# A change to a kernel

A Trainium2 kernel in raw Bass for eight cores. Each change is traced through the code before it is run; then its result is given, and at the end why.

## The inputs

From the reference program:

~~~python
kernel_name = 'mk_cond_resid_d2_seqx_r2_c8b920'
_drawn_inputs = setup_inputs
def setup_inputs(seed: int=0):
    np.random.seed(seed)
    _w = jnp.asarray
    def _rec_inputs():
        import jax
        import jax.numpy as jnp
        _rk = jax.random.key(seed)
        x = 7.22e-05 + 1 * jax.random.normal(jax.random.fold_in(_rk, 1), (8, 512, 1024), jnp.float32)
        _lenS = 512 - jax.random.randint(jax.random.fold_in(_rk, 7), (8,), 0, max(1, 512 // 4) + 1, jnp.int32)
        _lenS2 = 512 - jax.random.randint(jax.random.fold_in(_rk, 8), (8,), 0, max(1, 512 // 4) + 1, jnp.int32)
        cond_2048 = jax.random.bernoulli(jax.random.fold_in(_rk, 11), 0.5063, (8, 1024)).astype(jnp.float32)
        return (x, cond_2048)
    x, cond_2048 = _rec_inputs()
    def _L0_cond_setup():
        import jax, jax.numpy as jnp
        import numpy as np
        NH = 8
        NEG = -1e+30
        key = jax.random.key(seed)
        k1, k2, k3, k4 = jax.random.split(key, 4)
        B, D, T = (4, 512, 1024)
        x = jax.random.normal(k1, (B, D, T), dtype=jnp.float32)
        mask = jax.random.randint(k2, (B, T), 0, 2).astype(jnp.float32)
        lim = float(np.sqrt(6.0 / (D + D)))
        Wq = jax.random.uniform(k3, (D, D), dtype=jnp.float32, minval=-lim, maxval=lim)
        Wo = jax.random.uniform(k4, (D, D), dtype=jnp.float32, minval=-lim, maxval=lim)
        return {'x': x, 'mask': mask, 'Wq': Wq, 'Wo': Wo}
    _L0_cond_all = _L0_cond_setup()
    _L0_cond_in = {k: v for k, v in _L0_cond_all.items() if k in ('Wq', 'Wo')}
    del _L0_cond_all
    def _L1_cond_setup():
        import jax, jax.numpy as jnp
        import numpy as np
        key = jax.random.key(seed)
        k1, k2 = jax.random.split(key)
        B, T, C, K = (4, 2048, 1024, 4)
        x = jax.random.normal(k1, (B, T, C), dtype=jnp.float32)
        w = jax.random.normal(k2, (K, 1, C), dtype=jnp.float32) * 0.1
        return {'x': x, 'w': w}
    _L1_cond_all = _L1_cond_setup()
    _L1_cond_in = {k: v for k, v in _L1_cond_all.items() if k in ()}
    del _L1_cond_all
    return {'x': x, 'cond_2048': cond_2048, 'L0_cond_Wq': _L0_cond_in['Wq'], 'L0_cond_Wo': _L0_cond_in['Wo']}
def setup_inputs(seed=0):
    import zlib
    import numpy as np
    out = dict(_drawn_inputs(seed))
    spreads = {}
    factors = {}
    for name, (base, spread) in spreads.items():
        noise = np.random.default_rng([zlib.crc32(name.encode()), seed]).standard_normal(out[name].shape)
        drawn = base * np.exp(spread * noise) if base else spread * noise
        out[name] = jnp.asarray(drawn.astype(out[name].dtype))
    for name, factor in factors.items():
        out[name] = (out[name] * factor).astype(out[name].dtype)
    return out
~~~

## The kernel

This version passes the check below. Parts that the changes do not touch are left out, as marked.

~~~python
from contextlib import ExitStack
import concourse.bass as bass
from concourse import mybir
F32, F32R, F16, I32 = mybir.dt.float32, mybir.dt.float32r, mybir.dt.float16, mybir.dt.int32
ALU, ACT, AX = mybir.AluOpType, mybir.ActivationFunctionType, mybir.AxisListType
CORES, D, T, HEADS, TAPS = 8, 512, 1024, 8, 8
P = 128
DK = D // HEADS
DC = D // P
PAIRS = HEADS // 2
TT = T // P
SCALE = DK ** -0.5
NEG = -1e30
PAD = TAPS - 1
ROW = PAD + D + TAPS
BANK = 512
SHORT = 576
NT, UNITS = 5, 2 * PAIRS
WIDE, HALF = NT * P, SHORT // 2
BATCHES = (0, 1), (2, 3), (4,)
VALUE_TILES = (0, 1, 2), (3, 4)
PROBS = 6
X_PAIR, O_BANK, N_BANK = 4, 6, 7
PIECES = 4 * (((1, 1, 1), (1, 1, 1), (0, 0)),) + 2 * (((1, 0, 1), (1, 0, 1), (0, 0)),) + \
# ... lines 25 to 40 stand in the diff
MEAN_BANK = 6
LAG = 2
DEN_STEP = 2
SHIFT_SPOT = 1, 1
FULL_CONV_STEPS = (2,) * 8
PRODUCT_BUFFERS = 3
FULL_VECTOR_SPOTS = (PAIRS + 1, 0, 1), (PAIRS + 2, 0, 0), (PAIRS + 2, 4, 1)
S0, S1, X0, X1, O, N = SLOTS = range(6)
class Memory:
    pass
class Plan:
    def __init__(self, blocks):
        self.half, self.blocks = T // 2, blocks
        self.nt, self.wide = TT, T
        self.nq = max(b - a for a, b in blocks)
        self.units = [(qb, p) for qb in range(len(blocks)) for p in range(PAIRS)]
        self.n_p, self.n_s = 3, 2
        nt, units = self.nt, range(len(self.units))
        self.use, self.count, self.turn = {}, [0] * len(SLOTS), 0
        for i in range(nt):
            self._add(("T", i), (S0, S1, X0, X1)[i % 4])
        for key in self.opening():
            if key[0] == "M":
                self._add(key, (S0, S1)[self.pieces(key[1]).index(key[2]) % 2])
            elif key[0] != "MQ":
                self._add(key)
        self.beside = self._beside()
        self.steps = [(u, i) for u in units for i in range(nt)]
        for u in units:
            for i in range(nt):
                self._add(("S", u, i), (S0, S1)[(u * nt + i) % 2])
                for key in self.side(u, i):
                    self._add(key)
            self._add(("O", u), O)
        for n, j in enumerate(self.late_tiles()):
            self._add(("W", j), (S0, S1, X0)[n % 3])
        self._add(("DEN", units[-1]))
        self._add(("RB", units[-1]))
        self.conv_vector = self.early_tiles() + self.late_tiles()
        self.conv_ops = [(j, what) for j in self.conv_vector for what in ["add"] + list(range(TAPS))]
        self.conv_index = {op: n for n, op in enumerate(self.conv_ops)}
        self.conv_by, n = {}, 0
        for u in units:
            for i in range(nt):
                for key in self.side(u, i):
                    if key[0] == "W" and key[1] in self.conv_vector and key[3] == PAIRS:
                        n = max(n, self.conv_index[key[1], "add"] + 1)
                limit = min(m for m, (_, what) in enumerate(self.conv_ops) if what == "add" and m >= n)
                n = self.conv_by[u, i] = min(n + FULL_CONV_STEPS[u], limit)
        self.extras = list(range(nt))
    def _add(self, key, slot=None):
        if key[0] in ("DEN", "RB", "MB"):
            slot = N
        elif slot is None:
            slot = (X0, X1)[self.turn % 2]
            self.turn += 1
        if key[0] == "W":
            key = key[:2]
        self.use[key] = (slot, self.count[slot])
        self.count[slot] += 1
# ... lines 101 to 110 left out
    def opening(self):
        maxima, following = ([("M", u, piece) for piece in self.pieces(u)] for u in range(2))
        part = len(following) // 3
        n = len(maxima) // 2
        return ([("Q", 0, 0), ("Q", 0, 1)] + maxima[:2] + [("Q", 1, 0)] + maxima[2:n + 1]
                + maxima[n + 1:] + [("Q", 1, 1), ("V", 0, 0), ("V", 0, 1), ("SH", 0, 0), ("SH", 0, 1),
                                    ("Q", 2, 0)] + following[:part] + [("MQ",), ("V", 1, 0)]
                + following[part:2 * part] + [("MB",), ("Q", 2, 1), ("V", 1, 1)] + following[2 * part:])
    def _beside(self):
        nt, units = self.nt, range(len(self.units))
        beside = {(u, i, late): [] for u in units for i in range(nt) for late in range(2)}
        for u in units[1:]:
            beside[u, DEN_STEP, 1].append(("DEN", u - 1))
            beside[u, DEN_STEP + 1, 1].append(("RB", u - 1))
        for u in units[1:]:
            pieces, spots = self.pieces(u), self.maxima_spots(u)
            for n, piece in enumerate(pieces if u > 1 else []):
                beside[spots[n * len(spots) // len(pieces)]].append(("M", u, piece))
            for hh in range(2):
                beside[(u - 1, *SHIFT_SPOT)].append(("SH", u, hh))
        for a in range(2):
            for p in range(2, PAIRS):
                beside[p - 2, nt - 2 + a, 0].append(("V", p, a))
            beside[0, nt - 2 + a, 0].append(("Q", PAIRS - 1, a))
        for j, spot in zip(self.early_tiles(), FULL_VECTOR_SPOTS):
            beside[spot].append(("W", j, 0, PAIRS))
# ... lines 137 to 139 left out
        before = [(at - 1, nt - 1, 1)] if at > 0 else []
# ... lines 141 to 159 left out
    def summed(self, u, i):
# ... lines 161 to 167 left out
    def conv_end(self, j):
        return self.conv_index[j, TAPS - 1] + 1
# ... lines 170 to 180 left out
def gather(nc, pool, m, group):
    for j in range(*GROUPS[group]):
        nc.gpsimd.indirect_dma_start(m.xg[:, j, PAD:ROW], None, m.x_rows,
# ... lines 184 to 207 left out
def setup_pool(nc, pool, m):
# ... lines 209 to 218 left out
    nc.gpsimd.memset(m.ones[:], 1.0)
    nc.gpsimd.memset(m.xg[:, :, 0:PAD], 0.0).then_inc(m.shapes_ready, 1)
# ... lines 221 to 233 left out
def mean_values(nc, pe, m):
    pe.wait_ge(m.rows_summed, TT - 1)
    pe.wait_ge(m.shapes_ready, 3)
    for c in range(DC):
        last = nc.tensor.matmul(m.mean_sums[:, c:c + 1], m.mean_row[:, c * P:(c + 1) * P], m.ones[:, 0:1],
# ... lines 239 to 246 left out
def idle_products(nc, m, count):
    for n in range(count):
        nc.tensor.matmul(m.banks[O_BANK][:, :], m.ones_h[:], m.order_h[:, 0:BANK], start=True, stop=True)
def setup_tensor(nc, pe, m):
    pos = m.banks[7][:, 0:TT + 1]
# ... lines 252 to 255 left out
        last = nc.tensor.matmul(pos[:, j + 1:TT + 1], m.ones_h[:], m.mask_wide[:, j:j + 1].to_broadcast([P, TT - j]),
                                start=False, stop=True, skip_group_check=True)
    last.then_inc(m.counted, 1)
    pe.wait_ge(m.tokens_ready, 1)
    for group in range(len(GROUPS) - 1):
        if group > 1:
            pe.wait_ge(m.indices, group - 1)
        search(nc, pe, m, group, m.banks[FOUND_BANKS[group]])
# ... lines 264 to 273 left out
def setup_vector(nc, dve, m, r):
    pos = m.banks[7]
# ... lines 276 to 288 left out
    for hh in range(2):
        last = nc.vector.memset(f32(r.pick[hh * DK:hh * DK + 1, :]), 1.0)
# ... lines 291 to 312 left out
    take_indices(nc, dve, m, 0, m.banks[FOUND_BANKS[0]]).then_inc(m.indices, 1)
    for group in range(1, len(GROUPS) - 1):
        choose(nc, dve, m, group)
        take_indices(nc, dve, m, group, m.banks[FOUND_BANKS[group]]).then_inc(m.indices, 1)
def sum_rows(nc, pool, m, tiles):
    for j in tiles:
# ... lines 319 to 321 left out
        if j:
            total = m.xg[:, 0, PAD:PAD + D] if j == 1 else m.mean_row[:]
            nc.gpsimd.tensor_tensor(m.mean_row[:], total, m.xg[:, j, PAD:PAD + D], ALU.add).then_inc(m.rows_summed, 1)
def low_of_wo(nc, pool, m):
    pool.wait_ge(m.wo_high, 1)
    for c in range(DC):
        last = nc.gpsimd.tensor_tensor(m.wo_lo[:, c, :], m.wo_t[:, c, :], f32(m.wo_hi[:, c, :]), ALU.subtract)
# ... lines 329 to 334 left out
def path_memory(nc, plan):
    r = Memory()
    nq = plan.nq
    with ExitStack() as ctx:
# ... lines 339 to 341 left out
        r.q_parts = sb("q_parts", [P, PAIRS, 2, T], F32R)
        r.shift, r.ones_r = sb("shift", [P, 2, BANK], F32R), sb("ones_r", [P, P], F32R)
        r.v = sb("v", [P, PAIRS, T])
        r.prob = sb("prob", [P, plan.n_p, 2, nq])
        r.prob_sum = sb("prob_sum", [P, plan.n_s, 2, nq])
        r.recip = sb("recip", [P, TT])
        r.raw = sb("raw", [P, 2, nq])
# ... lines 349 to 351 left out
def tensor_program(nc, pe, m, r, plan):
    nt, half = plan.nt, plan.half
    last_unit = len(plan.units) - 1
    def claim(key):
        wait(pe, m.free[plan.slot(key)], plan.before(key))
        return m.psum[plan.slot(key)]
# ... lines 358 to 361 left out
    def transpose_rows(i):
        claim(("T", i))
# ... lines 364 to 366 left out
        for c in range(DC):
            last = nc.tensor.matmul(s[:, c * P:(c + 1) * P], m.xg[:, i, PAD + c * P:PAD + (c + 1) * P],
                                    m.diag[:, i, :], start=True, stop=True)
        filled(last, ("T", i))
    def project(p, a):
        q = claim(("Q", p, a))
# ... lines 373 to 386 left out
    def values(p, a):
        v = claim(("V", p, a))
        projected(p)
        for n, i in enumerate(plan.value_tiles(a)):
            for part in (1, 0):
                last = nc.tensor.matmul(v[:, n * P:(n + 1) * P], r.q_parts[:, p, part, i * P:(i + 1) * P],
                                        m.ident_r[:], start=part == 1, stop=part == 0)
        filled(last, ("V", p, a))
    def maxima(u, piece):
        p, (i, a, heads) = plan.units[u][1], piece
        s = claim(("M", u, piece))
        pe.wait_ge(m.q_high, 2 * (p + 1))
        for hh in heads:
            rows = slice(hh * DK, (hh + 1) * DK)
            high = r.q_parts[rows, p, 1, :]
# ... lines 402 to 404 left out
    def shift(u, hh):
        s = claim(("SH", u, hh))
# ... lines 407 to 413 left out
    def scores(u, i):
# ... lines 415 to 420 left out
        s = claim(("S", u, i))
        keys, queries = slice(i * P, (i + 1) * P), slice(q0, q1)
        for n in range(4):
            for hh in range(2):
                rows = slice(hh * DK, (hh + 1) * DK)
                low, high = r.q_parts[rows, p, 0, :], r.q_parts[rows, p, 1, :]
                w, x = ((high[:, keys], high[:, queries]), (low[:, keys], high[:, queries]),
                        (high[:, keys], low[:, queries]),
                        (r.ones_r[rows, :], r.shift[rows, u % 2, 0:q1 - q0]))[n]
                last = nc.tensor.matmul(s[:, hh, 0:q1 - q0], w, x, start=n == 0, stop=n == 3)
        filled(last, ("S", u, i))
    def context(u, i):
        qb, p = plan.units[u]
        nq = plan.blocks[qb][1] - plan.blocks[qb][0]
# ... lines 435 to 441 left out
        for hh in range(2):
            last = nc.tensor.matmul(m.psum[O][hh * DK:(hh + 1) * DK, 0:nq],
                                    r.v[:, p, i * P + hh * DK:i * P + (hh + 1) * DK],
                                    r.prob[:, (u * nt + i) % plan.n_p, hh, 0:nq], start=i == 0, stop=i == nt - 1)
        last.then_inc(m.contexts, 1)
    def denominators(u):
        s = claim(("DEN", u))
        pe.wait_ge(m.summed, plan.summed(u, nt - 1))
        n = len(plan.tiles(u))
        for t in range(2 * n):
            hh, i = divmod(t, n)
            last = nc.tensor.matmul(s[:, t:t + 1], r.prob_sum[:, u % plan.n_s, hh, i * P:(i + 1) * P],
                                    m.ones[:, 0:1], start=True, stop=True)
        filled(last, ("DEN", u))
    def spread(u):
        nq = plan.width(u)
        s = claim(("RB", u))
        pe.wait_ge(m.free[N], plan.after(("DEN", u)))
        n = len(plan.tiles(u))
        for i in range(n):
            cols = min(P, nq - i * P)
            for hh in range(2):
                last = nc.tensor.matmul(s[hh * DK:(hh + 1) * DK, i * P:i * P + cols],
                                        r.recip[:, hh * n + i:hh * n + i + 1].to_broadcast([P, DK]),
                                        m.ident[:, 0:cols], start=True, stop=True)
        filled(last, ("RB", u))
    def output_rows(j, pairs):
        if pairs[0] == 0:
            claim(("W", j))
        w = bank(("W", j))
        for c in pairs:
            for n, (ct, wo) in enumerate(((r.xt_hi, m.wo_hi), (r.xt_lo, m.wo_hi), (r.xt_hi, m.wo_lo))):
                last = nc.tensor.matmul(w, ct[:, c, j * P:(j + 1) * P], wo[:, c, :],
                                        start=c == 0 and n == 0, stop=c == PAIRS - 1 and n == 2)
        if pairs[-1] == PAIRS - 1:
            filled(last, ("W", j))
    def mean_row():
        s = claim(("MB",))
        pe.wait_ge(m.mean_taken, 1)
        pe.wait_ge(m.wo_high, 1)
        pe.wait_ge(m.wo_low, 1)
        for c in range(DC):
            for n, (mean, wo) in enumerate(((m.mean_hi, m.wo_hi), (m.mean_lo, m.wo_hi), (m.mean_hi, m.wo_lo))):
# ... lines 485 to 487 left out
    def work(key):
# ... lines 489 to 504 left out
        elif key[0] == "W":
            if key[1] == 0:
                pe.wait_ge(m.ctx_low, PAIRS)
                pe.wait_ge(m.wo_high, 1)
# ... lines 509 to 511 left out
    search(nc, pe, m, len(GROUPS) - 1, m.banks[FOUND_BANKS[-1]])
# ... lines 513 to 520 left out
    for u in range(len(plan.units)):
        for i in range(nt):
# ... lines 523 to 525 left out
            behind.append((u, i))
# ... lines 527 to 535 left out
    for n, j in enumerate(late):
        if n < 3:
            output_rows(j, range(PAIRS - 1))
# ... lines 539 to 541 left out
    for n, j in enumerate(late):
        output_rows(j, range(PAIRS - 1 if n < 3 else 0, PAIRS))
def scalar_program(nc, act, m, r, plan):
# ... lines 545 to 563 left out
    def shift(u, hh):
        s = ready(("SH", u, hh))
        row, n = hh * DK, len(plan.tiles(u)) * P
# ... lines 567 to 570 left out
    def probabilities(u, i):
        qb = plan.units[u][0]
        nq = plan.blocks[qb][1] - plan.blocks[qb][0]
        s = ready(("S", u, i))
        step = u * nt + i
        if step >= plan.n_p:
            act.wait_ge(m.contexts, step - plan.n_p + 1)
            act.wait_ge(m.summed, plan.summed(*divmod(step - plan.n_p, nt)))
        drained(nc.scalar.activation(r.prob[:, step % plan.n_p, :, 0:nq], s[:, :, 0:nq], ACT.Exp,
                                     bias=m.tail[:, i:i + 1], scale=SCALE), ("S", u, i))
    def raw_context(u):
        qb = plan.units[u][0]
        nq = plan.blocks[qb][1] - plan.blocks[qb][0]
        act.wait_ge(m.contexts, plan.contexts(u, nt - 1))
        wait(act, m.ctx_low, u - 1)
        nc.scalar.activation(r.raw[:, u % 2, 0:nq], m.psum[O][:, 0:nq], ACT.Copy).then_inc(m.free[O], 1)
# ... lines 587 to 623 left out
    nc.scalar.activation(m.wo_hi[:], m.wo_t[:], ACT.Copy).then_inc(m.wo_high, 1)
# ... lines 625 to 639 left out
def vector_program(nc, dve, m, r, plan):
# ... lines 641 to 685 left out
    def normalise(u):
        nq = plan.width(u)
        s = ready(("RB", u))
        dve.wait_ge(m.free[O], plan.after(("O", u)))
        raw = r.raw[:, u % 2, 0:nq]
        drained(nc.vector.tensor_tensor(raw, raw, s[:, 0:nq], ALU.mult), ("RB", u))
# ... lines 692 to 697 left out
    def add_attended(j):
        x, w = m.xg[:, j, PAD:PAD + D], first_bank(ready(("W", j)))
        dve.wait_ge(m.extra_added, j + 1)
        drained(nc.vector.scalar_tensor_tensor(x, w, m.valid[:, j:j + 1], x, ALU.mult, ALU.add), ("W", j))
    def conv_step(j, what):
        n = plan.conv_index[j, what]
        x, y = m.xg[:, j, PAD:PAD + D], m.y[:, j, :]
# ... lines 705 to 707 left out
        elif what == 0:
            dve.wait_ge(m.free[plan.slot(("W", j))], plan.after(("W", j)))
# ... lines 710 to 712 left out
        else:
            tap = what - 1
            ins = nc.vector.scalar_tensor_tensor(y, m.xg[:, j, tap:tap + D],
                                                 m.xg[:, j, PAD + D + tap:PAD + D + tap + 1], y,
# ... lines 717 to 721 left out
    def conv_to(count):
        for j, what in plan.conv_ops[next_conv[0]:count]:
            conv_step(j, what)
        next_conv[0] = max(next_conv[0], count)
    def work(key):
# ... lines 727 to 736 left out
        elif key[0] == "W" and key[3] == PAIRS:
            conv_to(plan.conv_index[key[1], "add"] + 1)
# ... lines 739 to 741 left out
    take_indices(nc, dve, m, len(GROUPS) - 1, m.banks[FOUND_BANKS[-1]]).then_inc(m.indices, 1)
# ... lines 743 to 752 left out
    for u in range(len(plan.units)):
        for i in range(nt):
# ... lines 755 to 758 left out
            conv_to(plan.conv_by[u, i])
# ... lines 760 to 762 left out
    conv_to(len(plan.conv_ops))
def gpsimd_program(nc, pool, m, r, plan):
# ... lines 765 to 772 left out
    def add_extra(i):
        pool.wait_ge(m.extra_made, i + 1)
        to = m.xg[:, i, PAD:PAD + D]
# ... lines 776 to 785 left out
    for u, (qb, _) in enumerate(plan.units):
        nq = plan.blocks[qb][1] - plan.blocks[qb][0]
        total = r.prob_sum[:, u % plan.n_s, :, 0:nq]
        for i in range(1, nt):
            step = u * nt + i
            if i == 1:
# ... lines 792 to 794 left out
                first = r.prob[:, (step - 1) % plan.n_p, :, 0:nq]
            else:
                pool.wait_ge(m.summed, plan.summed(u, i) - 1)
                first = total
            pool.wait_ge(m.free[plan.slot(("S", u, i))], plan.after(("S", u, i)))
            nc.gpsimd.tensor_tensor(total, first, r.prob[:, step % plan.n_p, :, 0:nq], ALU.add).then_inc(m.summed, 1)
# ... lines 801 to 806 left out
def tiles_of(u):
    return (0, 1, 2) if u < PAIRS else (3, 4)
def queries_of(u):
    return (0, 3 * P) if u < PAIRS else (3 * P, SHORT)
# ... lines 811 to 814 left out
class Order:
    def __init__(self):
        self.index, self.banks, self.prior = {}, {}, {}
# ... lines 818 to 821 left out
                   (("Q", 1, 1), 6), (("M", 0, 1, 1), X_PAIR), (("M", 0, 2, 1), 2),
                   (("V", 0, 0), 1), (("V", 0, 1), N_BANK), (("SH", 0), 0),
                   (("M", 1, 0, 0), X_PAIR), (("M", 1, 1, 0), 2)]
        side = {(0, 0): [(("Q", 2, 0), N_BANK), (("Q", 2, 1), 4)],
                (0, 1): [(("Q", 3, 0), N_BANK), (("Q", 3, 1), 4)],
                (0, 2): [(("F",), N_BANK)],
                (1, 0): [(("MEAN",), N_BANK), (("V", 1, 0), 4), (("V", 1, 1), 5)],
                (2, 0): [(("V", 2, 0), N_BANK), (("V", 2, 1), 4), (("MB",), 5)],
                (3, 0): [(("V", 3, 0), N_BANK), (("V", 3, 1), 4)],
                (5, 1): [(("W", 0), 4)],
# ... lines 832 to 839 stand in the diff
        for key, bank in opening:
            self._add(key, bank)
        pieces = [("M", u, i, a) for u in range(1, UNITS) for a in range(2) for i in tiles_of(u)]
        pieces = [key for key in pieces if key not in self.opening]
        self.side, self.pieces = {}, {}
        for u in range(UNITS):
            for b, steps in enumerate(BATCHES):
                self.pieces[u, b] = []
                for spot, count in enumerate(PIECES[u][b]):
                    self.pieces[u, b].append(pieces[:count])
                    pieces = pieces[count:]
                self.side[u, b] = [key for key, _ in side.get((u, b), [])]
                for spot, here in enumerate(self.pieces[u, b]):
                    for key in here:
                        self._add(key, X_PAIR)
                    if spot < len(steps):
                        self._add(("S", u, steps[spot]), 2 * ((u * NT + steps[spot]) % 2))
                for key, bank in side.get((u, b), []):
                    self._add(key, bank)
                for v, i in contexts_at(u, b):
                    if i == 0:
                        self._add(("O", v), O_BANK)
# ... lines 862 to 867 stand in the diff
            return
        banks = (bank, bank + 1) if key[0] in ("S", "M") else (bank,)
        self.index[key] = self.counts.get(key[0], 0)
        self.counts[key[0]] = self.index[key] + 1
        self.banks[key] = banks
        self.prior[key] = sorted({self.holder[n] for n in banks if n in self.holder})
        self.holder.update({n: key for n in banks})
    def done(self, key):
        return self.index[key] + 1
# ... lines 877 to 880 left out
    def closing(self, u, b):
        here = self.maxima(u, b)
        return [v for v in range(1, UNITS) if self.last_piece(v) in here]
def summed_to(u, i):
    return u * (NT - 1) + max(i, 1)
def short_memory(nc, m):
    r = Memory()
    with ExitStack() as ctx:
# ... lines 889 to 891 left out
        r.q_parts = sb("q_parts", [P, PAIRS, 2, WIDE], F32R)
        r.v = sb("v", [P, PAIRS, WIDE])
        r.prob = sb("prob", [P, PROBS, 2, 3 * P])
        r.prob_sum = sb("prob_sum", [P, 2, 2, 3 * P])
        r.raw = m.x_by_channel[:, DC - 1, 0:2 * 3 * P].rearrange("p (n q) -> p n q", n=2)
        r.product = m.x_by_channel[:, 0:2, :].rearrange("p c t -> p (c t)")[:, 0:PRODUCTS * D].rearrange(
            "p (n d) -> p n d", d=D)
# ... lines 899 to 903 left out
        r.tap_diag = [sb("tap_diag", [P, TAPS, P], F32R)]
    return r
def late_memory(nc, m, r):
    with ExitStack() as ctx:
        def sb(name, shape, dt=F32):
            return ctx.enter_context(nc.sbuf_tensor(f"{name}_late", shape, dt))
        r.rows_hi = [sb(f"rows_hi{n}", [P, PAD + D], F32R) for n in range(len(TENSOR_TILES))]
        r.rows_lo = [sb(f"rows_lo{n}", [P, PAD + D], F32R) for n in range(len(TENSOR_TILES))]
        r.tap_diag += [sb(f"tap_diag{n}", [P, TAPS, P], F32R) for n in range(1, len(TENSOR_TILES))]
def short_tensor(nc, pe, m, r, order):
    def claim(key):
        for k in order.prior[key]:
            pe.wait_ge(m.taken[k[0]], order.done(k))
        return m.banks[order.banks[key][0]]
    def claim_pair(key):
        claim(key)
        return m.pairs[order.banks[key][0] // 2]
    def taken(key):
        pe.wait_ge(m.taken[key[0]], order.done(key))
    def made(ins, key):
        ins.then_inc(m.made[key[0]], 1)
    def transpose_rows(i):
        s = claim(("T", i))
        pe.wait_ge(m.rows_in[i], 16)
        pe.wait_ge(m.diag_ready, i + 1)
        for c in range(DC):
            last = nc.tensor.matmul(s[:, c * P:(c + 1) * P], m.xg[:, i, PAD + c * P:PAD + (c + 1) * P],
                                    m.diag[:, i, :], start=True, stop=True)
        made(last, ("T", i))
    def project(p, a):
        q = claim(("Q", p, a))
        if p == 0:
            taken(("T", 2 if a == 0 else NT - 1))
            pe.wait_ge(m.indices, len(GROUPS) - 1)
        cols = slice(a * HALF, (a + 1) * HALF)
        for n, (w, xt) in enumerate(((m.wq_hi, r.xt_hi), (m.wq_hi, r.xt_lo), (m.wq_lo, r.xt_hi))):
# ... lines 940 to 944 left out
        made(last, ("Q", p, a))
    def values(p, a):
        v = claim(("V", p, a))
        taken(("Q", p, 1))
        pe.wait_ge(m.ident_ready, 1)
        for n, i in enumerate(VALUE_TILES[a]):
            for part in (1, 0):
                last = nc.tensor.matmul(v[:, n * P:(n + 1) * P], r.q_parts[:, p, part, i * P:(i + 1) * P],
                                        m.ident_r[:], start=part == 1, stop=part == 0)
        made(last, ("V", p, a))
    def maxima(u, i, a):
        p = u % PAIRS
        s = claim_pair(("M", u, i, a))
        pe.wait_ge(m.q_high, order.done(("Q", p, 0 if a == 0 and (i + 1) * P <= HALF else 1)))
        pe.wait_ge(m.blanked, 3)
        for hh in range(2):
            high = r.q_parts[hh * DK:(hh + 1) * DK, p, 1, :]
            last = nc.tensor.matmul(s[:, hh, 0:HALF], high[:, i * P:(i + 1) * P], high[:, a * HALF:(a + 1) * HALF],
                                    start=True, stop=True)
        made(last, ("M", u, i, a))
    def shift(u):
        s = claim(("SH", u))
# ... lines 967 to 971 left out
        made(last, ("SH", u))
    def scores(u, i):
        p, (q0, q1) = u % PAIRS, queries_of(u)
# ... lines 975 to 979 left out
        for n in range(4):
            for hh in range(2):
                rows = slice(hh * DK, (hh + 1) * DK)
                low, high = r.q_parts[rows, p, 0, :], r.q_parts[rows, p, 1, :]
                w, x = ((high[:, keys], high[:, queries]), (high[:, keys], low[:, queries]),
                        (low[:, keys], high[:, queries]), (r.pick[rows, :], r.shift[rows, u % 2, 0:q1 - q0]))[n]
                last = nc.tensor.matmul(s[:, hh, 0:q1 - q0], w, x, start=n == 0, stop=n == 3)
        made(last, ("S", u, i))
    def context(u, i):
        p, (q0, q1) = u % PAIRS, queries_of(u)
        if i == 0:
            claim(("O", u))
            if u < PAIRS:
                taken(("V", p, 1))
        taken(("S", u, i))
        for hh in range(2):
            last = nc.tensor.matmul(m.banks[O_BANK][hh * DK:(hh + 1) * DK, 0:q1 - q0],
                                    r.v[:, p, i * P + hh * DK:i * P + (hh + 1) * DK],
                                    r.prob[:, (u * NT + i) % PROBS, hh, 0:q1 - q0], start=i == 0, stop=i == NT - 1)
        last.then_inc(m.contexts, 1)
# ... lines 1000 to 1009 stand in the diff
            claim(("W", j))
            pe.wait_ge(m.wo_high, DC)
            pe.wait_ge(m.wo_low, DC)
        pe.wait_ge(m.ctx_low, PAIRS if j < 3 else PAIRS + pairs[-1] + 1)
        w = m.banks[order.banks["W", j][0]]
        for p in pairs:
            for n, (ct, wo) in enumerate(((r.xt_hi, m.wo_hi), (r.xt_lo, m.wo_hi), (r.xt_hi, m.wo_lo))):
                last = nc.tensor.matmul(w, ct[:, p, j * P:(j + 1) * P], wo[:, p, :],
# ... lines 1018 to 1034 stand in the diff
        for c in range(DC):
            last = nc.tensor.matmul(s, r.xbar[:, c:c + 1].to_broadcast([P, P]), m.wq_t[:, c, :],
                                    start=c == 0, stop=c == DC - 1)
        made(last, ("MEAN",))
    def mean_row():
        s = claim(("MB",))
        pe.wait_ge(m.taken["MEAN"], 1)
        for c in range(DC):
            last = nc.tensor.matmul(s[:, c * P:(c + 1) * P], r.attended_mean[:, c:c + 1].to_broadcast([P, P]),
                                    m.ident[:], start=True, stop=True)
        made(last, ("MB",))
    def work(key):
# ... lines 1047 to 1060 left out
        elif key[0] == "W":
            output_rows(key[1], range(PAIRS) if key[1] < 3 else range(2))
        elif key[0] == "C":
            convolve(key[1])
        elif key[0] == "F":
            search(nc, pe, m, len(GROUPS) - 1, claim(key))
    idle_products(nc, m, WARM[-1])
    for key in order.opening:
        work(key)
    for u in range(UNITS):
        for b, steps in enumerate(BATCHES):
            for spot, here in enumerate(order.pieces[u, b]):
                for key in here:
                    work(key)
                if spot < len(steps):
                    scores(u, steps[spot])
            for key in order.side[u, b]:
                work(key)
            for step in contexts_at(u, b):
                context(*step)
            if b == 1 and u:
                denominators(u - 1)
    for i in BATCHES[-1]:
        context(UNITS - 1, i)
# ... lines 1085 to 1092 stand in the diff
    def made(key):
        act.wait_ge(m.made[key[0]], order.done(key))
        return m.banks[order.banks[key][0]]
    def taken(ins, key):
        ins.then_inc(m.taken[key[0]], 1)
    def high_of_rows(i):
        s = made(("T", i))
        nc.scalar.activation(r.xt_hi[:, :, i * P:(i + 1) * P], s.rearrange("p (c n) -> p c n", c=DC),
                             ACT.Copy).then_inc(m.t_high, 1)
    def high_of_projection(p, a):
        s = made(("Q", p, a))
        nc.scalar.activation(r.q_parts[:, p, 1, a * HALF:(a + 1) * HALF], s[:, 0:HALF],
                             ACT.Copy).then_inc(m.q_high, 1)
    def copy_values(p, a):
        s, tiles = made(("V", p, a)), VALUE_TILES[a]
        taken(nc.scalar.activation(r.v[:, p, tiles[0] * P:(tiles[-1] + 1) * P], s[:, 0:len(tiles) * P], ACT.Copy),
              ("V", p, a))
    def shift(u):
        s, n = made(("SH", u)), len(tiles_of(u)) * P
        if u > 1:
            act.wait_ge(m.made["S"], order.done(("S", u - 2, NT - 1)))
        taken(nc.scalar.activation(r.shift[:, u % 2, 0:n], s[:, 0:n], ACT.Copy), ("SH", u))
    def probabilities(u, i):
        nq, step = queries_of(u)[1] - queries_of(u)[0], u * NT + i
        act.wait_ge(m.made["S"], order.done(("S", u, i)))
        s = m.pairs[order.banks["S", u, i][0] // 2]
        if step >= PROBS:
            act.wait_ge(m.contexts, step - PROBS + 1)
            act.wait_ge(m.summed, summed_to(*divmod(step - PROBS, NT)))
        taken(nc.scalar.activation(r.prob[:, step % PROBS, :, 0:nq], s[:, :, 0:nq], ACT.Exp,
                                   bias=m.tail[:, i:i + 1], scale=SCALE), ("S", u, i))
    def raw_context(u):
        nq = queries_of(u)[1] - queries_of(u)[0]
        act.wait_ge(m.contexts, (u + 1) * NT)
        wait(act, m.ctx_low, u - 1)
        taken(nc.scalar.activation(r.raw[:, u % 2, 0:nq], m.banks[O_BANK][:, 0:nq], ACT.Copy), ("O", u))
    def high_of_context(u):
        q0, q1 = queries_of(u)
        act.wait_ge(m.normalised, u + 1)
        nc.scalar.activation(r.xt_hi[:, u % PAIRS, q0:q1], m.banks[N_BANK][:, 0:q1 - q0],
# ... lines 1133 to 1138 left out
    def high_of_wo(c):
        act.wait_ge(m.wo_in, 16)
        nc.scalar.activation(m.wo_hi[:, c, :], m.wo_t[:, c, :], ACT.Copy).then_inc(m.wo_high, 1)
    def mean_row():
        s = made(("MB",))
        taken(nc.scalar.activation(m.mean_row[:], s, ACT.Copy), ("MB",))
    def spread_tap(turn, tap):
        j = TENSOR_TILES[turn]
        act.wait_ge(m.taps_ready, 1)
        factor = m.xg[:, j, PAD + D + tap:PAD + D + tap + 1] if tap < PAD else m.last_tap[:, j:j + 1]
        nc.scalar.activation(r.tap_diag[turn][:, tap, :], m.ident[:], ACT.Copy,
                             scale=factor).then_inc(m.taps_spread, 1)
    def high_of_attended(j):
        act.wait_ge(m.taken["W"], order.done(("W", j)))
        nc.scalar.activation(r.rows_hi[TENSOR_TILES.index(j)][:], m.xg[:, j, 0:PAD + D],
                             ACT.Copy).then_inc(m.rows_high, 1)
    def product(n):
        j, tap = MADE[n]
        if n == 0:
            act.wait_ge(m.taps_ready, 1)
        if n >= PRODUCTS:
            act.wait_ge(m.extra_added, EXTRAS.index(MADE[n - PRODUCTS]) + 1)
        rows, factor = ((m.mean_row[:], m.invalid[:, j:j + 1]) if tap is None else
                        (m.xg[:, j, tap:tap + D], m.xg[:, j, PAD + D + tap:PAD + D + tap + 1]))
        nc.scalar.activation(r.product[:, n % PRODUCTS, :], rows, ACT.Copy, scale=factor).then_inc(m.extra_made, 1)
    def last_product(j):
        act.wait_ge(m.extra_added, EXTRAS.index((j, None)) + 1)
        nc.scalar.activation(m.y[:, j, :], m.xg[:, j, PAD:PAD + D], ACT.Copy,
# ... lines 1167 to 1173 left out
    def copy_convolved(j):
        s = made(("C", j))
        taken(nc.scalar.activation(m.y[:, j, :], s, ACT.Copy), ("C", j))
    def work(key):
# ... lines 1178 to 1187 left out
        elif key[0] == "C":
            copy_convolved(key[1])
    for i in range(NT):
        high_of_rows(i)
    for key in order.opening:
        work(key)
    for u in range(UNITS):
        for b, steps in enumerate(BATCHES):
            for i in steps:
                probabilities(u, i)
            for key in order.side[u, b]:
                work(key)
            if b == 0 and u:
                raw_context(u - 1)
            if b == 2 and u:
                high_of_context(u - 1)
            if u == 0 and b < 2:
                channel_means(b)
            if u < DC and b == 2:
                high_of_wo(u)
            products_to(MADE_BY[u][b])
            for turn, at in enumerate(SPREAD_AT):
                if u == at:
                    for tap in range(TAPS * b // 3, TAPS * (b + 1) // 3):
                        spread_tap(turn, tap)
# ... lines 1213 to 1218 stand in the diff
    def made(key):
        dve.wait_ge(m.made[key[0]], order.done(key))
        return m.banks[order.banks[key][0]]
    def taken(ins, key):
        ins.then_inc(m.taken[key[0]], 1)
    def low_of_rows(i):
        s = made(("T", i))
        dve.wait_ge(m.t_high, i + 1)
        cols = slice(i * P, (i + 1) * P)
        taken(nc.vector.tensor_tensor(r.xt_lo[:, :, cols], s.rearrange("p (c n) -> p c n", c=DC),
                                      f32(r.xt_hi[:, :, cols]), ALU.subtract), ("T", i))
    def low_of_projection(p, a):
        s = made(("Q", p, a))
        dve.wait_ge(m.q_high, order.done(("Q", p, a)))
        low, high = (r.q_parts[:, p, n, a * HALF:(a + 1) * HALF] for n in range(2))
        taken(nc.vector.tensor_tensor(low, s[:, 0:HALF], f32(high), ALU.subtract), ("Q", p, a))
    def mean_through_wo(chunks):
        values = made(("MEAN",))
# ... lines 1237 to 1243 left out
    def maxima(u, i, a):
        made(("M", u, i, a))
        s = m.pairs[order.banks["M", u, i, a][0] // 2]
        taken(nc.vector.tensor_reduce(r.neg_max[:, u % 2, a, :, i - tiles_of(u)[0]], s[:, :, 0:HALF], AX.X,
                                      ALU.max, negate=True), ("M", u, i, a))
    def combine(u):
        n = len(tiles_of(u))
        dve.wait_ge(m.taken["M"], order.done(order.last_piece(u)))
        if u > 1:
            dve.wait_ge(m.made["SH"], order.done(("SH", u - 2)))
# ... lines 1254 to 1258 left out
    def normalise(u):
        nq = queries_of(u)[1] - queries_of(u)[0]
        s = made(("DEN", u))
        rows = s[:, 0:nq]
        nc.vector.reciprocal(rows, rows).then_inc(m.inverted, 1)
        dve.wait_ge(m.taken["O"], order.done(("O", u)))
        dve.wait_ge(m.inverted, u + 1)
        nc.vector.tensor_tensor(rows, r.raw[:, u % 2, 0:nq], rows, ALU.mult).then_inc(m.normalised, 1)
    def low_of_context(u):
        q0, q1 = queries_of(u)
        dve.wait_ge(m.ctx_high, u + 1)
        nc.vector.tensor_tensor(r.xt_lo[:, u % PAIRS, q0:q1], m.banks[N_BANK][:, 0:q1 - q0],
                                f32(r.xt_hi[:, u % PAIRS, q0:q1]), ALU.subtract).then_inc(m.ctx_low, 1)
    def add_attended(j):
        x, w = m.xg[:, j, PAD:PAD + D], made(("W", j))
        dve.wait_ge(m.extra_added, EXTRAS.index((j, None)) + 1)
        taken(nc.vector.scalar_tensor_tensor(x, w, m.valid[:, j:j + 1], x, ALU.mult, ALU.add), ("W", j))
    def low_of_attended(j):
        turn = TENSOR_TILES.index(j)
        dve.wait_ge(m.taken["W"], order.done(("W", j)))
        dve.wait_ge(m.rows_high, turn + 1)
        nc.vector.tensor_tensor(r.rows_lo[turn][:], m.xg[:, j, 0:PAD + D], f32(r.rows_hi[turn][:]),
                                ALU.subtract).then_inc(m.rows_low, 1)
    def conv_step(j, tap):
        x, y = m.xg[:, j, PAD:PAD + D], m.y[:, j, :]
        if tap == PAD:
            if j < NT:
                dve.wait_ge(m.taken["W"], order.done(("W", j)))
            else:
                dve.wait_ge(m.extra_added, EXTRAS.index((j, None)) + 1)
# ... lines 1289 to 1291 left out
        else:
            dve.wait_ge(m.conv, CONV_STEPS.index((j, tap - 1 if tap else PAD)) + 1)
            ins = nc.vector.scalar_tensor_tensor(y, m.xg[:, j, tap:tap + D],
                                                 m.xg[:, j, PAD + D + tap:PAD + D + tap + 1], y,
                                                 ALU.mult, ALU.add)
        ins.then_inc(m.conv, 1)
    def conv_to(count):
        for step in CONV_STEPS[next_step[0]:count]:
            conv_step(*step)
        next_step[0] = max(next_step[0], count)
    def work(key):
# ... lines 1303 to 1306 left out
        elif key[0] == "F":
            taken(take_indices(nc, dve, m, len(GROUPS) - 1, m.banks[N_BANK]), key)
        elif key[0] == "W" and key[1] < 3:
# ... lines 1310 to 1313 left out
    for i in range(NT):
        low_of_rows(i)
    for key in order.opening:
        work(key)
        if key == order.last_piece(0):
            combine(0)
    for u in range(UNITS):
        for b, steps in enumerate(BATCHES):
            for n, key in enumerate(order.maxima(u, b)):
                work(key)
                if n == 0 and b == 0 and 1 < u <= PAIRS + 1:
                    low_of_context(u - 2)
            for v in order.closing(u, b):
# ... lines 1327 to 1329 left out
            if (u, b) == (1, 1):
                for j in range(TT):
                    dve.wait_ge(m.rows_in[j], 16)
                dve.wait_ge(m.shapes_ready, 3)
                nc.vector.tensor_scalar(m.last_tap[:], m.xg[:, :, ROW - 1], 1.0, None,
                                        ALU.add).then_inc(m.taps_ready, 1)
                dve.wait_ge(m.taps_ready, 1)
            for key in order.side[u, b]:
                work(key)
            if (u, b) == (0, 1):
# ... lines 1340 to 1348 stand in the diff
    add_attended(3)
    low_of_attended(LAST_TENSOR)
    conv_to(len(CONV_STEPS))
def short_gpsimd(nc, pool, m, r, order):
    def scatter(j):
        nc.gpsimd.indirect_dma_start(m.out, bass.IndirectOffsetOnAxis(ap=m.token_at[:, j:j + 1], axis=0),
                                     m.y[:, j, :], None).then_inc(m.stored, 16)
    def store(j):
        if j in TENSOR_TILES:
            pool.wait_ge(m.taken["C"], order.done(("C", j)))
        elif j in POOL_TILES:
            pool.wait_ge(m.extra_added, EXTRAS.index((j, PAD - 1)) + 1)
        else:
            pool.wait_ge(m.conv, CONV_STEPS.index((j, PAD - 1)) + 1)
        scatter(j)
    def low_of_wo_chunk(c):
        pool.wait_ge(m.wo_high, c + 1)
        nc.gpsimd.tensor_tensor(m.wo_lo[:, c, :], m.wo_t[:, c, :], f32(m.wo_hi[:, c, :]),
                                ALU.subtract).then_inc(m.wo_low, 1)
    def extra(n):
        j, tap = EXTRAS[n]
        x, y = m.xg[:, j, PAD:PAD + D], m.y[:, j, :]
        if n == 0:
            pool.wait_ge(m.taken["MB"], 1)
        if tap == 0:
            pool.wait_ge(m.last_products, POOL_TILES.index(j) + 1)
        if tap:
            pool.wait_ge(m.extra_added, n)
        if (j, tap) in MADE:
            made = MADE.index((j, tap))
            pool.wait_ge(m.extra_made, made + 1)
            more = r.product[:, made % PRODUCTS, :]
        else:
            more = m.mean_row[:]
        to = x if tap is None else y
        ins = nc.gpsimd.tensor_tensor(to, to, more, ALU.add)
        ins.then_inc(m.extra_added, 1)
    done = 0
# ... lines 1387 to 1393 stand in the diff
                if u > 1:
                    pool.wait_ge(m.made["DEN"], order.done(("DEN", u - 2)))
                first = r.prob[:, (step - 1) % PROBS, :, 0:nq]
            else:
                pool.wait_ge(m.summed, summed_to(u, i) - 1)
                first = total
            nc.gpsimd.tensor_tensor(total, first, r.prob[:, step % PROBS, :, 0:nq], ALU.add).then_inc(m.summed, 1)
        if u == 0:
            pool.wait_ge(m.taken["F"], 1)
            gather(nc, pool, m, len(GROUPS) - 1)
        if u < DC:
            low_of_wo_chunk(u)
        for n in range(done, EXTRAS_BY[u]):
            extra(n)
        done = EXTRAS_BY[u]
        for j in STORES[u]:
            store(j)
    for j in STORES[UNITS]:
        store(j)
    pool.wait_ge(m.stored, 16 * TT)
def cond_attn_conv(nc, x_rows, x, maskT, wqT, woT, wo, out):
    with ExitStack() as ctx:
        def sb(name, shape, dt=F32):
            return ctx.enter_context(nc.sbuf_tensor(name, shape, dt))
# ... lines 1418 to 1423 left out
        weights = sb("weights_then_rows", [P, 2 * DC * D])
        m.wq_t, m.wo_t = (w.rearrange("p (c n) -> p c n", c=DC) for w in (weights[:, 0:DC * D], weights[:, DC * D:]))
        m.y = weights[:].rearrange("p (j d) -> p j d", j=TT)
        m.wq_hi, m.wq_lo = sb("wq_hi", [P, DC, D], F32R), sb("wq_lo", [P, DC, D], F32R)
        m.wo_hi, m.wo_lo = sb("wo_hi", [P, DC, D], F32R), sb("wo_lo", [P, DC, D], F32R)
        m.xg = sb("xg", [P, TT, ROW])
        m.ident, m.ident_r = sb("ident", [P, P]), sb("ident_r", [P, P], F32R)
        m.ones, m.ones_h = sb("ones", [P, P]), sb("ones_h", [P, P], F16)
# ... lines 1432 to 1439 left out
        m.x_by_channel, m.wo_by_row = sb("x_by_channel", [P, DC, T]), sb("wo_by_row", [P, DC, D])
        m.xbar, m.mean_row = sb("xbar", [P, DC]), sb("mean_row", [P, D])
# ... lines 1442 to 1445 left out
        m.banks = [s[:, a, :] for s in two for a in range(2)] + [s[:, :] for s in one]
        m.psum = m.pairs[0:2] + m.banks[X_PAIR:]
        m.mean_column, m.mean_sums = (m.banks[MEAN_BANK][:, n * DC:(n + 1) * DC] for n in range(2))
        m.iotas, m.blank, m.shapes_ready = sem("iotas"), sem("blank"), sem("shapes_ready")
        m.mask_in, m.mask_ready, m.wq_in = sem("mask_in"), sem("mask_ready"), sem("wq_in")
        m.wo_in, m.counted, m.mirrored = sem("wo_in"), sem("counted"), sem("mirrored")
# ... lines 1452 to 1455 left out
        m.wq_high, m.wq_low, m.wo_high = sem("wq_high"), sem("wq_low"), sem("wo_high")
# ... lines 1457 to 1459 left out
        m.contexts, m.summed, m.conv = sem("contexts"), sem("summed"), sem("conv")
# ... lines 1461 to 1463 left out
        m.extra_made, m.extra_added, m.last_products = sem("extra_made"), sem("extra_added"), sem("last_products")
        m.normalised = sem("normalised")
        m.taps_spread, m.rows_high, m.blanked = sem("taps_spread"), sem("rows_high"), sem("blanked")
        m.made = {kind: sem(f"made_{kind}") for kind in KINDS}
        m.taken = {kind: sem(f"taken_{kind}") for kind in KINDS[:-1]}
        m.taken["DEN"], m.inverted = m.ctx_low, sem("inverted")
        m.rows_low, m.wo_rows_in = sem("rows_low"), sem("wo_rows_in")
# ... lines 1471 to 1478 left out
            m.before = early_sb("before", [P, P], F16)
# ... lines 1480 to 1510 left out
def kernel(x, cond_2048, L0_cond_Wq, L0_cond_Wo):
# ... lines 1512 to 1521 left out
    out = nc.dram_tensor("out", [T, D], F32, kind="ExternalOutput").ap()
# ... lines 1523 to 1525 left out
~~~

## The check

Each version is built for the chip and then run in the instruction-level simulator with its race detector on. The run must end, and the outputs must be finite and agree with the reference within bounds. A version can fail by a data race, a semaphore race, a deadlock, NaN or inf, wrong values, a read of memory that it has not written, or a refusal by the build. The simulator fills memory that was never written with NaN and refuses most reads of bytes that still belong to an earlier tile. The race detector takes semaphore waits and drains, with what follows from them, as order. Queue order serves between TensorE's matmuls and transposes, except in the row-tile case below; on another engine it does not order a compute instruction's write after an earlier compute instruction's read, whatever the distance. It also counts as data races, when nothing orders them, two engines on one PSUM bank and 32-partition quadrant, reads included; two matmuls from different row tiles of one tiling mode into one bank and quadrant; and two Pool instructions in which different Q7 cores both read or both write the same 16 partitions, the cores being counted from each operand's start partition. A wait on an engine's compute instruction covers its earlier compute instructions. Most reads of SBUF or PSUM bytes last written under another tensor's name are refused, padding included.

## Change 1, to the kernel above

~~~diff
--- before.py
+++ after.py
@@ -25,16 +25,17 @@
     2 * (((0, 0, 0), (0, 0, 0), (0, 0)),)
 KINDS = "T", "Q", "M", "V", "SH", "S", "O", "W", "C", "F", "MEAN", "MB", "DEN"
 TENSOR_TILES, POOL_TILES, LAST_TENSOR = (0, 2, 4), (7,), 4
-SPREAD_AT = PAIRS - 1, PAIRS, PAIRS + 1
+SPREAD_AT = PAIRS - 1, PAIRS + 1, PAIRS + 2
 TAP_ORDER = (PAD,) + tuple(range(PAD))
 CONV_STEPS = [(j, tap) for tap in TAP_ORDER for j in (5, 6)] + [(j, tap) for j in (1, 3) for tap in TAP_ORDER]
 CONV_BY = 5 * ((0, 0, 0),) + ((2, 5, 8), (11, 14, 17), (20, 22, 24))
-EXTRAS = [(j, None) for j in (5, 6, 0, 1, 2, 3, 4, 7)] + [(7, tap) for tap in range(PAD)]
-EXTRAS_BY = 0, 0, 0, 2, 5, 8, 12, 15
+EXTRAS = [(5, None), (6, None), (7, None), (0, None), (7, 0), (7, 1), (7, 2), (1, None), (7, 3), (7, 4), (2, None),
+          (7, 5), (7, 6), (3, None), (4, None)]
+EXTRAS_BY = 0, 0, 3, 6, 9, 12, 15, 15
 MADE = [(j, tap) for j, tap in EXTRAS if j < NT or tap is not None]
 PRODUCTS = 3
-MADE_BY = (0, 0, 0), (0, 0, 0), (0, 0, 0), (0, 0, 1), (2, 3, 3), (4, 5, 5), (6, 8, 9), (10, 11, 12)
-STORES = (), (), (), (), (), (), (0,), (5, 6), (1, 7, 2, 4, 3)
+MADE_BY = (0, 0, 0), (0, 0, 0), (0, 1, 1), (1, 2, 3), (4, 5, 6), (7, 8, 9), (10, 11, 12), (12, 12, 12)
+STORES = (), (), (), (), (), (), (7, 0), (5, 6), (1, 2, 4, 3)
 GROUPS = (0, 1), (1, 3), (3, 5), (5, TT)
 FOUND_BANKS = 3, 1, 3, 1
 WARM = 2, 2, 3, 2
@@ -832,8 +833,7 @@
                 (5, 2): [(("W", 1), 5), (("A", 0), None)],
                 (6, 0): [(("W", 2), 4)],
                 (6, 1): [(("C", 0), 5), (("A", 2), None)],
-                (7, 0): [(("C", 2), 5)],
-                (7, 1): [(("W", 3), 4), (("W", 4), 5)]}
+                (7, 1): [(("W", 4), 4), (("W", 3), 5)]}
         for u in range(UNITS - 1):
             side[u, 2] = [(("SH", u + 1), 2 * ((u * NT + NT) % 2))] + side.get((u, 2), [])
         self.opening = [key for key, _ in opening]
@@ -862,6 +862,7 @@
                 if b == 1 and u:
                     self._add(("DEN", u - 1), N_BANK)
         self._add(("DEN", UNITS - 1), N_BANK)
+        self._add(("C", 2), 1)
         self._add(("C", LAST_TENSOR), 0)
     def _add(self, key, bank):
         if bank is None:
@@ -1000,10 +1001,16 @@
     def denominators(u):
         nq = queries_of(u)[1] - queries_of(u)[0]
         s = claim(("DEN", u))
-        pe.wait_ge(m.summed, summed_to(u, NT - 1))
-        for hh in range(2):
-            last = nc.tensor.matmul(s[hh * DK:(hh + 1) * DK, 0:nq], m.ones[:, 0:DK],
-                                    r.prob_sum[:, u % 2, hh, 0:nq], start=True, stop=True)
+        terms = [r.prob_sum[:, u % 2]]
+        if u == UNITS - 1:
+            pe.wait_ge(m.summed, summed_to(u, NT - 2))
+            terms.append(r.prob[:, (u * NT + NT - 1) % PROBS])
+        else:
+            pe.wait_ge(m.summed, summed_to(u, NT - 1))
+        for n, term in enumerate(terms):
+            for hh in range(2):
+                last = nc.tensor.matmul(s[hh * DK:(hh + 1) * DK, 0:nq], m.ones[:, 0:DK], term[:, hh, 0:nq],
+                                        start=n == 0, stop=n == len(terms) - 1)
         made(last, ("DEN", u))
     def output_rows(j, pairs):
         if pairs[0] == 0:
@@ -1018,17 +1025,25 @@
                                         start=p == 0 and n == 0, stop=p == PAIRS - 1 and n == 2)
         if pairs[-1] == PAIRS - 1:
             made(last, ("W", j))
+    def convolve_part(j, part):
+        turn = TENSOR_TILES.index(j)
+        if part:
+            pe.wait_ge(m.rows_low, turn + 1)
+            rows = r.rows_lo[turn]
+        else:
+            claim(("C", j))
+            pe.wait_ge(m.taps_spread, (turn + 1) * TAPS)
+            pe.wait_ge(m.rows_high, turn + 1)
+            rows = r.rows_hi[turn]
+        y = m.banks[order.banks["C", j][0]]
+        for tap in range(TAPS):
+            last = nc.tensor.matmul(y, r.tap_diag[turn][:, tap, :], rows[:, tap:tap + D],
+                                    start=part == 0 and tap == 0, stop=part == 1 and tap == TAPS - 1)
+        if part:
+            made(last, ("C", j))
     def convolve(j):
-        y, turn = claim(("C", j)), TENSOR_TILES.index(j)
-        pe.wait_ge(m.taps_spread, (turn + 1) * TAPS)
-        pe.wait_ge(m.rows_high, turn + 1)
-        for part, rows in enumerate((r.rows_hi[turn], r.rows_lo[turn])):
-            if part:
-                pe.wait_ge(m.rows_low, turn + 1)
-            for tap in range(TAPS):
-                last = nc.tensor.matmul(y, r.tap_diag[turn][:, tap, :], rows[:, tap:tap + D],
-                                        start=part == 0 and tap == 0, stop=part == 1 and tap == TAPS - 1)
-        made(last, ("C", j))
+        convolve_part(j, 0)
+        convolve_part(j, 1)
     def mean_values():
         s = claim(("MEAN",))
         pe.wait_ge(m.channel_mean, DC)
@@ -1085,8 +1100,10 @@
     denominators(UNITS - 1)
     output_rows(4, [2])
     output_rows(3, [2])
+    convolve_part(2, 0)
     output_rows(4, [3])
     output_rows(3, [3])
+    convolve_part(2, 1)
     convolve(LAST_TENSOR)
 def short_scalar(nc, act, m, r, order):
     next_product = [0]
@@ -1213,6 +1230,7 @@
     raw_context(UNITS - 1)
     high_of_context(UNITS - 1)
     high_of_attended(LAST_TENSOR)
+    copy_convolved(2)
     copy_convolved(LAST_TENSOR)
 def short_vector(nc, dve, m, r, order):
     next_step = [0]
@@ -1340,9 +1358,9 @@
                 choose(nc, dve, m, len(GROUPS) - 1)
             if b == 2 and u > PAIRS:
                 low_of_context(u - 1)
-            conv_to(CONV_BY[u][b])
             if b == 1 and u:
                 normalise(u - 1)
+            conv_to(CONV_BY[u][b])
     normalise(UNITS - 1)
     low_of_context(UNITS - 1)
     add_attended(4)
@@ -1387,7 +1405,7 @@
     for u in range(UNITS):
         nq = queries_of(u)[1] - queries_of(u)[0]
         total = r.prob_sum[:, u % 2, :, 0:nq]
-        for i in range(1, NT):
+        for i in range(1, NT if u < UNITS - 1 else NT - 1):
             step = u * NT + i
             pool.wait_ge(m.taken["S"], step + 1)
             if i == 1:
~~~

### Trace

1. Hunks in the diff's order.
- SPREAD_AT moves the ScalarE tap spreads of turns 1 and 2 to u=5 and u=6.
- EXTRAS, EXTRAS_BY, MADE_BY and STORES reorder Pool's additions into `m.xg` and `m.y[:, 7, :]`, ScalarE's products, and the scatters.
- `side` drops C2 from (7, 0), swaps the banks of W3 and W4, and puts C2 in bank 1 at the tail.
- `denominators(7)` adds the last probability tile on TensorE.
- `convolve` is split in two parts.
- `copy_convolved(2)` is placed at ScalarE's tail.
- `normalise` goes ahead of `conv_to`.
- Pool's sum for u=7 stops at i=3.

2. SPREAD_AT. Turn 1 increments `taps_spread` to 16 in u=5, and turn 2 to 24 in u=6. `convolve_part(2, 0)` waits for 16 and the last convolve waits for 24. Both come after the unit loop on PE, so the counts are reached.

3. EXTRAS by index: 0 (5,N), 1 (6,N), 2 (7,N), 3 (0,N), 4 (7,0), 5 (7,1), 6 (7,2), 7 (1,N), 8 (7,3), 9 (7,4), 10 (2,N), 11 (7,5), 12 (7,6), 13 (3,N), 14 (4,N), with N for None. MADE keeps 12 of them: 0 (0,N), 1 (7,0), 2 (7,1), 3 (7,2), 4 (1,N), and so on.

4. Is `mean_row` complete when product 0 reads it, now at (2, 1)? ScalarE writes it at (2, 0) under MB, in bank 5. The maxima piece at (2, 1), spot 0, claims banks 4 and 5, so PE waits `m.taken["MB"]` before `scores(2, 2)`. ScalarE waits for that S in `probabilities(2, 2)` before product 0. That path orders the pair.

5. Can Pool do extras 0 to 2 at u=2, as rows 5 to 7 arrive by DMA? VectorE waits `m.rows_in[j]` for all j at (1, 1). Its later maxima release X_PAIR to PE, PE's scores follow, and Pool waits `m.taken["S"]` through step 14. The landed rows are therefore ordered before the additions.

6. Do the new counts block each other? At (4, 0) product 3 needs `extra_added` 4, which is extra 3 in Pool's u=3. At (4, 1) product 4 needs 5, at (4, 2) product 5 needs 6, and both are also Pool's u=3. Extra 5 needs `extra_made` 3, from product 2 at (3, 2). Middle trip: (5, 0) product 6 needs 7, Pool's u=4. Last: (6, 2) product 11 needs MADE[8] = (7,5), so 12, reached in Pool's u=5. `add_attended(2)` at (6, 0) needs 11, also u=5. No cycle appears, provided that `last_product` is issued before extra 4 needs it.

7. When is `last_product(7)` issued, and what does it overwrite? It waits for `EXTRAS.index((j, None)) + 1`, now 3, met in Pool's u=2. Then it writes `m.y[:, 7, :]`. The body of `products_to` is left out. Extra 4, which is (7,0), waits `m.last_products` 1, and product 4 waits for extra 4. So `last_product` must precede product 4 at (4, 0), or the queues stop. Product 1, which is (7,0), reads `xg[:, 7]` after extra 2, and the only printed wait giving that order is the one in `last_product`. That places it ahead of product 1. MADE_BY[3] = (1, 2, 3) issues product 1 at (3, 1).

8. Which bytes are those? `m.y = weights[:].rearrange("p (j d) -> p j d", j=TT)` gives y[7] the columns 7*512 to 8*512. `m.wo_t` is `weights[:, DC * D:]`, starting at 4*512, so its chunk 3 is columns 7*512 to 8*512. The bytes are the same.

9. Is chunk 3 finished with by (3, 1)? ScalarE's `if u < DC and b == 2: high_of_wo(u)` reads `wo_t[:, 3, :]` only at (3, 2). Pool's `low_of_wo_chunk(3)` runs in u=3 after `wo_high` 4. Both reads come after the write of y[7]. In the old order (7,0) was product 5, issued at (5, 1), after both reads; the new schedule moves it ahead.

10. What follows? `wo_hi[:, 3]` and `wo_lo[:, 3]` are made from scaled rows of tile 7 instead of Wo. `output_rows` uses both with p=3 for every W tile, so tiles 0 to 4 get a wrong quarter of the contraction. The values stay finite.

11. Would the detector object first? ScalarE's read follows its own write in one strict FIFO queue, with product 1, the last probability, the shift and the context copy between. Pool waits on `wo_high`, whose fourth increment comes after the write. Pool's later write of y[7] at extra 4 follows its own chunk read and the ScalarE read. Both views belong to one tensor, `weights_then_rows`, so no name differs. The Trainium skill does warn that an adjacent dependent instruction can read stale data on ScalarE without a wait; here several instructions lie between. If the hidden call instead came at (3, 2) after `high_of_wo(3)`, the write would be unordered with Pool's chunk read, a race.

12. `denominators(7)`: Pool's total reaches 7*4+3 = 31, and `summed_to(7, 3)` is 31. `r.prob` slot 39 % 6 = 3 was awaited through `taken(("S", u, i))` in `context(7, 4)`. The start and stop flags cover n=0 and n=1 per half, and the halves write different quadrants. This closes.

13. Tail banks. C2 claims bank 1, whose earlier holder is S step 38, in banks 0 and 1; `claim` waits for it. C4 takes bank 0 after the same S. W4 takes bank 4 after W2, W3 takes bank 5 after C0. C indices are 0, 1, 2 for tiles 0, 2, 4, and ScalarE's copies run in that order.

14. `normalise` before `conv_to` needs only `made` DEN, `taken` O and its own `inverted` of the previous unit, and `denominators(u - 1)` waits on neither conv step. Store 7 at u=6 waits for 13, within that unit's 15.

15. Weighing: the early write over `wo_t` chunk 3 is met first. On the order forced by the printed waits it corrupts Wo with no unordered access, so finite wrong values are forecast; a race report is the nearest alternative, since `products_to` is unseen.

Verdict before the run: it gives wrong values (chance of passing: 6 in 100).

### Result

The version failed with a data race.

~~~text
RaceCondition: Single-core race (core 0)
READ(weights_then_rows) without proper synchronization with prior op WRITE(weights_then_rows) which is Activation instruction #71, but this READ is only synchronized with Activation instructions through #70.
Prior Instruction I-3351 : ACT Activation wait:S[extra_added]>=3 out=[dt.float32@weights_then_rows_set+3584:[[4096, 128], [1, 512]]] in=[dt.float32@xg_set+3696:[[4216, 128], [1, 512]], 0, dt.float32@last_tap_set+7:[[8, 128], [1, 1]], 0] func=ActivationFunctionType.Copy  update:S[last_products]++1
Current Instruction I-3369 : ACT Activation wait:S[wo_in]>=16 out=[dt.float32r@wo_hi_set+1536:[[2048, 128], [1, 512]]] in=[dt.float32@weights_then_rows_set+3584:[[4096, 128], [1, 512]], 0, 1, 0] func=ActivationFunctionType.Copy  update:S[wo_high]++1
~~~

## Trying a fix

Steps 8 and 9 found it: Activation #71, waiting `extra_added` 3, is `last_product(7)`; offset 3584 is y[7] and `wo_t` chunk 3. I-3369 is `high_of_wo(3)`. The repair must put `last_product` after both chunk readers: later products, plus a `wo_low` wait for Pool's read.

~~~diff
--- before.py
+++ after.py
@@ -35,5 +35,5 @@
 MADE = [(j, tap) for j, tap in EXTRAS if j < NT or tap is not None]
 PRODUCTS = 3
-MADE_BY = (0, 0, 0), (0, 0, 0), (0, 1, 1), (1, 2, 3), (4, 5, 6), (7, 8, 9), (10, 11, 12), (12, 12, 12)
+MADE_BY = (0, 0, 0), (0, 0, 0), (0, 1, 1), (1, 1, 3), (4, 5, 6), (7, 8, 9), (10, 11, 12), (12, 12, 12)
 STORES = (), (), (), (), (), (), (7, 0), (5, 6), (1, 2, 4, 3)
 GROUPS = (0, 1), (1, 3), (3, 5), (5, TT)
@@ -1180,4 +1180,5 @@
         nc.scalar.activation(r.product[:, n % PRODUCTS, :], rows, ACT.Copy, scale=factor).then_inc(m.extra_made, 1)
     def last_product(j):
+        act.wait_ge(m.wo_low, DC)
         act.wait_ge(m.extra_added, EXTRAS.index((j, None)) + 1)
         nc.scalar.activation(m.y[:, j, :], m.xg[:, j, PAD:PAD + D], ACT.Copy,
~~~

At (3, 2) `high_of_wo(3)` precedes `products_to(3)`. Pool's chunk 3 waits for the fourth `wo_high`, so `wo_low` 4 orders both reads before the write. Pool reaches it after sums that need probabilities already issued and `made` DEN of unit 1, which TensorE gives at (2, 1), and before extra 4 needs `last_products`, so no cycle appears. The likely placement of `last_product` in the left-out `products_to` and a later fault hidden by this one remain the risks. Chance of passing: 82 in 100.

The patched version passed the check.

The pass bears out the early write over chunk 3, though the patched version was not run on a chip. Both hunks together cure the fault: both chunk reads now precede the write. "later products" is loose: only product 1 moves, from (3, 1) to (3, 2). Holding products 1 and 2 until u=4 was another place, but it would still need the `wo_low` wait and was not run. `products_to` was left out; neither hunk was tested alone.

## Why change 1 failed

The deciding rule comes from the check: outside TensorE, queue order alone is no order, so a same-engine read after a write needs a wait or a drain that covers the write. Such a wait after the early write would have removed only this report. `wo_hi` would still be made from overwritten bytes, because the kernel needs both chunk reads before the write.

In the starting kernel `last_product(7)` waited for `extra_added` 8, reached in Pool's u=5, after both engines had read every chunk of `wo_t`.

A chip would be harmed (not run): ScalarE is strict FIFO by the Trainium skill's PSUM page, so `wo_hi` chunk 3 would be made from overwritten bytes, in whole or part.

The trace in hindsight. Steps 7 to 10 found the right write, bytes and reader. Step 11 went wrong: "ScalarE's read follows its own write in one strict FIFO queue". It took queue order, plus instructions lying between, as order for the detector. `high_of_wo` prints a single wait, `act.wait_ge(m.wo_in, 16)`, which says nothing of `last_product`. The trace itself cited the same-engine stale-read warning and then set it aside by distance. The run failed with the race report, so step 15's "no unordered access", carried over from step 11, is false, and it should have ranked the race above wrong values.

The last sentence of step 11 was useful: with the write after `high_of_wo(3)` at (3, 2), Pool's chunk read would still be unordered with it. The `wo_low` wait of the patched version supplies that order.

Step 9 misplaces the old schedule: product 5 was issued when the count reached 6, at (6, 0), not (5, 1). Step 7 says product 4 is at (4, 0); step 6 rightly has (4, 1). Neither changes the finding.

To carry over. When a reordered schedule moves a write earlier into memory shared by two views, list every remaining read of the other view, on every engine. First settle which access must come first, then require a semaphore wait or a drain that orders the two that way; for compute instructions outside TensorE this holds even when one queue holds both.
